# A change to a kernel

A Trainium2 kernel in raw Bass. Each change is traced through the code before it is run; then its result is given, and at the end why.

## The inputs

The reference program's inputs, by name, type and shape:

~~~text
L0_attn_x: float32 [1, 2048, 256]
L0_attn_q_a_w: float32 [682, 256]
L0_attn_q_a_ln: float32 [682]
L0_attn_q_b_w: float32 [2048, 682]
L0_attn_kv_a_w: float32 [96, 256]
L0_attn_kv_a_ln: float32 [32]
L0_attn_kv_b_w: float32 [3072, 32]
L0_attn_o_w: float32 [256, 2048]
L0_ffn_gate_w: float32 [256, 32]
L0_ffn_w_gate: float32 [32, 256, 176]
L0_ffn_w_up: float32 [32, 256, 176]
L0_ffn_w_down: float32 [32, 176, 256]
L0_ffn_sw_gate: float32 [256, 352]
L0_ffn_sw_up: float32 [256, 352]
L0_ffn_sw_down: float32 [352, 256]
L0_c: float32 [1, 256]
L0_wmod: float32 [256, 1536]
~~~

## The kernel

This version passes the check below. Parts that the changes do not touch are left out, as marked.

~~~python
from contextlib import ExitStack
import numpy as np
import concourse.bass as bass
from concourse import mybir
F32 = mybir.dt.float32
F32R = mybir.dt.float32r
F16 = mybir.dt.float16
I32 = mybir.dt.int32
U32 = mybir.dt.uint32
ALU = mybir.AluOpType
ACT = mybir.ActivationFunctionType
AX = mybir.AxisListType
ds = bass.ds
P = 128
S = 2048
D = 256
T = S // P
DK = D // P
# ... lines 19 to 21 left out
C = 32
# ... lines 23 to 26 left out
QR = 682
RT = -(-QR // P)
RL = QR - (RT - 1) * P
HC = H * C
QC = 512
E = 32
TOPK = 6
GROUPS = 4
EPG = E // GROUPS
M = 176
MH = M // 2
RW = D + 1 + TOPK
WIN = DK * 2 * M
WOUT = 2 * D
SLOT_TILES = S * TOPK // P + E
STEPS_V = 2 * 9
MX = T
SCALE = float(1.0 / np.sqrt(np.float32(QK)))
STEPS = 32
P_SCALE = 2.0 ** 14
C_SCALE = 16.0
CP = 64
# ... lines 49 to 51 left out
class Chain:
    def __init__(self, engine, semaphore):
        self.engine, self.semaphore, self.before, self.now = engine, semaphore, 0, 0
# ... lines 55 to 58 left out
    def mark(self, instruction):
        instruction.then_inc(self.semaphore, 1)
        self.now += 1
# ... lines 62 to 65 left out
        self.before, self.now = self.start + i * each, 0
    def leave(self, end, unit=1):
        assert self.now == self.each * unit, (self.now, self.each, unit)
        self.before, self.now = self.start + end * self.each, 0
def program(nc, a, out):
    top = ExitStack()
    with top:
        def sb(stack, name, cols, dt=F32, parts=P):
            return stack.enter_context(nc.sbuf_tensor(name, [parts, cols], dt))
        x = sb(top, "x", T * D)
        ident = sb(top, "ident", P)
        ones = sb(top, "ones", P)
# ... lines 78 to 83 left out
        ranked_dram = nc.dram_tensor("ranked_out", [SLOT_TILES * P + TOPK * S, D], F32, kind="Internal").ap()
        att = ExitStack()
        with att:
            hT = sb(att, "hT", DK * S)
            weff = sb(att, "weff", DK * H * KA)
            c_hi = sb(att, "c_hi", T * CP, F16)
            c_lo = sb(att, "c_lo", T * CP, F16)
# ... lines 91 to 96 left out
def mods_and_weights(nc, a, x, ident, ones, mod, wov, hT, weff, c_hi, c_lo, cosq, sinq, keys, cbar):
    st = ExitStack()
    with st:
        def sb(name, cols, dt=F32):
            return st.enter_context(nc.sbuf_tensor(name, [P, cols], dt))
        def pb(name):
            return st.enter_context(nc.psum_tensor(name, [P, 512], F32))
        def sem(name):
            return st.enter_context(nc.semaphore(name))
        QUARTERS = T // 4
        HALVES = 8
        BUFS = 3
        ccol = sb("ccol", 3 * DK)
        cwide = sb("cwide", DK * P)
        mscale = sb("mscale", 2 * DK)
        gate_sign = sb("gate_sign", D)
        wmod = sb("wmod", DK * 6 * D)
# ... lines 114 to 116 left out
        gram = sb("gram", DK * D)
        wkvT = sb("wkvT", DK * KA)
        lnkv = sb("lnkv", C)
        wkz = sb("wkz", H * C)
        wqb = [sb(f"wqb{n}", RT * D) for n in range(BUFS)]
        woT = cbar[:, 0:H * D]
        wv = cbar[:, H * D:H * D + H * C]
        ckv = cbar[:, 5120:5120 + T * KA]
        wqs = cbar[:, 5120 + T * KA:5120 + T * KA + RT * D]
# ... lines 126 to 132 stand in the diff
        rc = sb("rc", T)
        prod = sb("prod", DK * QC)
        root = sb("root", QC)
        kbuf = sb("kbuf", 4 * P)
# ... lines 137 to 139 left out
        caug = sb("caug", T * CP)
        kr_hi, kr_lo, kc_pair, kc_one = keys
        p_t = [pb("p_t0"), pb("p_t1")]
        p_k = pb("p_k")
        p_m = pb("p_m")
# ... lines 145 to 151 stand in the diff
        ld_qb = [sem(f"ld_qb{n}") for n in range(BUFS)]
        ld_rope = sem("ld_rope")
        ld_wk = sem("ld_wk")
        ld_ov = sem("ld_ov")
        consts = sem("consts")
# ... lines 157 to 159 left out
        silu_ready = sem("silu_ready")
        wide_ready = sem("wide_ready")
        col_mm = sem("col_mm")
        col_ready = sem("col_ready")
# ... lines 164 to 170 stand in the diff
        gram_ready = sem("gram_ready")
        h_ready = sem("h_ready")
        t_mm = sem("t_mm")
        ht_ready = sem("ht_ready")
# ... lines 175 to 181 stand in the diff
        sum_mm = sem("sum_mm")
        sum_ready = sem("sum_ready")
        sum_root = sem("sum_root")
        b_mm = sem("b_mm")
        b_used = sem("b_used")
        k_ready = sem("k_ready")
# ... lines 188 to 191 left out
        keys_ready = sem("keys_ready")
        lat_mm = sem("lat_mm")
        ov_mm = sem("ov_mm")
        ov_used = sem("ov_used")
# ... lines 196 to 212 stand in the diff
            sp.dma_start(wkz[:, :], a["wk"]).then_inc(ld_wk, 16)
            sp.dma_start(woT, a["woT"]).then_inc(ld_ov, 16)
            sp.dma_start(wv, a["wv"]).then_inc(ld_ov, 16)
            for g in range(BUFS, HALVES):
                sp.wait_ge(b_mm, g - BUFS + 1)
                sp.dma_start(wqb[g % BUFS][:, :], a["wqb"][g, :, :]).then_inc(ld_qb[g % BUFS], 16)
        @block.gpsimd
        def _(gp):
            step = Chain(gp, pool)
            step(gp.memset(ident[:, :], 0.0))
# ... lines 223 to 228 stand in the diff
            step(gp.memset(caug[:, :], 0.0))
            gp.memset(caug[:, :].rearrange("p (t n) -> p t n", t=T)[:, :, C:C + 1], 1.0).then_inc(consts, 1)
            for q in range(QUARTERS):
                base, rest = q % 2 * ROPE, (1 - q % 2) * ROPE
                cols = slice(q * QC, (q + 1) * QC)
                turned, kept = slice(base, base + ROPE), slice(rest, rest + C)
                gp.wait_ge(kraw_ready, q + 1)
                for part in (turned, slice(rest, rest + ROPE)):
                    gp.tensor_copy(kr_hi[part, cols], kraw[turned, :]).then_inc(hi_ready, 1)
                for b in range(2):
                    for tile in (kc_one, kc_pair):
                        gp.tensor_copy(tile[b * ROPE:b * ROPE + C, cols], kraw[kept, :]).then_inc(hi_ready, 1)
# ... lines 241 to 246 left out
                gp.sem_inc(keys_ready, 1)
        @block.scalar
        def _(act):
            w4 = weff[:, :].rearrange("p (k h n) -> p k h n", k=DK, n=KA)
            act.wait_ge(ld_c, 16)
            act.activation(ccol[:, DK:2 * DK], ccol[:, 0:DK], ACT.Exp, scale=-1.0).then_inc(exp_c, 1)
            act.wait_ge(ld_qa, 32)
# ... lines 254 to 263 stand in the diff
                    last = act.activation(hT[:, k * S + t * P:k * S + (t + 1) * P], p_t[t % 2][:, k * P:(k + 1) * P],
                                          ACT.Identity, bias=mscale[:, DK + k:DK + k + 1], scale=mscale[:, k:k + 1])
                last.then_inc(ht_ready, 1)
            def squares(q):
                act.wait_ge(kv_ready, q + 1)
                for t in range(4 * q, 4 * q + 4):
                    last = act.activation(junk[:, t * C:(t + 1) * C], ckv[:, t * KA + ROPE:(t + 1) * KA], ACT.Square,
                                          accum_out=ssq[:, t:t + 1])
                last.then_inc(squares_ready, 1)
            def keep_half(g):
                act.wait_ge(b_mm, g + 1)
                bank = p_b[(g + 1) % 2]
                if g < HALVES // 2:
                    act.copy(w4[:, :, 4 * g:4 * g + 4, 0:ROPE],
# ... lines 278 to 294 stand in the diff
        @block.vector
# ... lines 296 to 324 stand in the diff
                v.tensor_scalar(hbuf[:, t % 4 * D:(t % 4 + 1) * D], x[:, t * D:(t + 1) * D], mv[:, t * 2:t * 2 + 1],
                                rstd[:, t:t + 1], ALU.subtract, ALU.mult).then_inc(h_ready, 1)
            def keep_mods():
                for c in range(2):
# ... lines 329 to 334 stand in the diff
                    step(v.tensor_scalar(gate_sign[:, :], g, 0.0, 2.0, ALU.is_ge, ALU.mult))
                    step(v.tensor_scalar(gate_sign[:, :], gate_sign[:, :], -1.0, None, ALU.add))
                    step(v.tensor_tensor(g, g, gate_sign[:, :], ALU.mult))
                    step(v.scalar_tensor_tensor(out=g, in0=g, scalar=0.25, in1=gate_sign[:, :], op0=ALU.max,
                                                op1=ALU.mult))
# ... lines 340 to 348 stand in the diff
                    last = v.tensor_tensor(prod[:, m * QC:(m + 1) * QC], p_y[m][:, :],
                                           hT[:, m * S + q * QC:m * S + (q + 1) * QC], ALU.mult)
                last.then_inc(prod_ready, 1)
# ... lines 352 to 358 stand in the diff
                    v.wait_ge(k_mm, q)
                for j in range(4):
                    t = q * 4 + j
                    kb = kbuf[:, j * P:(j + 1) * P]
                    latent = ckv[:, t * KA + ROPE:(t + 1) * KA]
                    v.tensor_copy(kb[:, base:base + ROPE], ckv[:, t * KA:t * KA + ROPE])
                    v.scalar_tensor_tensor(out=caug[:, t * CP:t * CP + C], in0=latent, scalar=rc[:, t:t + 1], in1=lnkv[:, :],
                                           op0=ALU.mult, op1=ALU.mult)
# ... lines 367 to 378 stand in the diff
                step(last)
            def turn_keys(q):
                base, rest = q % 2 * ROPE, (1 - q % 2) * ROPE
                tok = slice(q // 2 * QC, (q // 2 + 1) * QC)
                turned = slice(base, base + ROPE)
# ... lines 384 to 386 left out
                for dst, from_ in ((base + HALF, base), (base, base + HALF)):
                    step.mark(v.tensor_tensor(rot_b[dst:dst + HALF, :], p_m[from_:from_ + HALF, :],
                                              sinq[from_:from_ + HALF, tok], ALU.mult))
                if q:
                    v.wait_ge(keys_ready, q)
                v.tensor_copy(kraw[rest:rest + C, :], p_m[rest:rest + C, :]).then_inc(k_used, 1)
# ... lines 393 to 414 stand in the diff
                                ALU.mult).then_inc(ov_used, 1)
        @block.tensor
        def _(pe):
            def gram_of_a():
                pe.wait_ge(ld_qa, 32)
                for m in range(DK):
                    for r in range(RT):
                        last = pe.matmul(p_b[0][:, m * D:(m + 1) * D], wqa[:, r * D + m * P:r * D + (m + 1) * P],
                                         wqa[:, r * D:(r + 1) * D], start=(r == 0), stop=(r == RT - 1),
                                         skip_group_check=True)
                last.then_inc(gram_mm, 1)
            def turn(t):
                pe.wait_ge(h_ready, t + 1)
                if t >= 2:
                    pe.wait_ge(ht_ready, t - 1)
                for k in range(DK):
                    last = pe.transpose(p_t[t % 2][:, k * P:(k + 1) * P],
                                        hbuf[:, t % 4 * D + k * P:t % 4 * D + (k + 1) * P], ident[:, :])
                last.then_inc(t_mm, 1)
            def keys_and_latents(t):
                q, j = t // 4, t % 4
                pe.wait_ge(ht_ready, t + 1)
                if q and j == 0:
                    pe.wait_ge(kv_ready, q)
                for k in range(DK):
                    last = pe.matmul(p_k[:, j * KA:(j + 1) * KA], hT[:, k * S + t * P:k * S + (t + 1) * P],
                                     wkvT[:, k * KA:(k + 1) * KA], start=(k == 0), stop=(k == DK - 1),
                                     skip_group_check=True)
                if j == 3:
# ... lines 444 to 451 stand in the diff
                        last = pe.matmul(p_y[m][:, :], gram[:, k * D + m * P:k * D + (m + 1) * P],
                                         hT[:, k * S + q * QC:k * S + (q + 1) * QC], start=(k == 0), stop=(k == DK - 1))
                last.then_inc(y_mm, 1)
            def sum_products(q):
                pe.wait_ge(prod_ready, q + 1)
                if q:
                    pe.wait_ge(k_used, q)
                else:
                    pe.wait_ge(col_ready, 1)
                for m in range(DK):
                    last = pe.matmul(p_m[:, :], ones[:, :], prod[:, m * QC:(m + 1) * QC], start=(m == 0), stop=(m == DK - 1))
                last.then_inc(sum_mm, 1)
            def turn_key_rows(q):
                pe.wait_ge(k_ready, q + 1)
                pe.wait_ge(sum_ready, q + 1)
                for j in range(4):
                    last = pe.transpose(p_m[:, j * P:(j + 1) * P], kbuf[:, j * P:(j + 1) * P], ident[:, :])
                last.then_inc(k_mm, 1)
            def half_group(g):
                bank, held = p_b[(g + 1) % 2], wqb[g % BUFS]
                pe.wait_ge(scaled, RT)
                pe.wait_ge(ld_qb[g % BUFS], 16 * (g // BUFS + 1))
                if g == 1:
                    pe.wait_ge(gram_ready, 1)
                if g >= 2:
                    pe.wait_ge(b_used, g - 1)
                for m in range(2):
                    for r in range(RT):
                        rows = slice(r * D + m * P, r * D + (m + 1) * P)
                        wide = slice(r * D, (r + 1) * D)
                        left, right = (wqs[:, rows], held[:, wide]) if g < HALVES // 2 else (held[:, rows], wqs[:, wide])
# ... lines 483 to 519 stand in the diff
                    h = 4 * g + j
# ... lines 521 to 526 stand in the diff
            for k in range(DK):
                for n in range(H // 2):
# ... lines 529 to 534 stand in the diff
        def sb(name, cols, dt=F32):
            return st.enter_context(nc.sbuf_tensor(name, [P, cols], dt))
        def pb(name, cols=QC):
            return st.enter_context(nc.psum_tensor(name, [P, cols], F32))
        def sem(name):
            return st.enter_context(nc.semaphore(name))
# ... lines 541 to 577 left out
        BEGUN = [[sum(len(MAX_AT[i][c]) for i in range(g)) for c in range(2)] for g in range(len(MAX_AT))]
        def plan(g, first=False, more=True, after=True):
            rounds, at, done, open_max = [], [0, 0], list(BEGUN[g]), [False, False]
# ... lines 581 to 613 left out
        block = st.enter_context(nc.Block())
        @block.sync
        def _(sp):
            rows = slots_dram.rearrange("(n p r) d -> n p (r d)", p=P, r=4)
            sp.wait_ge(zero_rows, 3)
            with sp.Fori(0, E * S // (4 * P) + 1) as n:
                sp.dma_start(rows[ds(n, 1), :, :].rearrange("a p n -> (a p) n"), zeros[:, :]).then_inc(zeroed, 16)
            gate, lower, limits, numbers, tokens, own, regions = routing
            for k in range(DK):
                sp.dma_start(gate[:, k * E:(k + 1) * E], a["gate"][k * P:(k + 1) * P, :]).then_inc(zeroed, 16)
            for name, tensor in (("lower", lower), ("limits", limits), ("numbers", numbers), ("tokens", tokens), ("own", own),
                                 ("regions", regions)):
                sp.dma_start(tensor[:, :], a[name]).then_inc(zeroed, 16)
            sp.wait_ge(zeroed, 16 * (E * S // (4 * P) + 1 + DK + 6))
        @block.gpsimd
        def _(gp):
            gp.memset(prob_scale[:, :], float(np.log(P_SCALE))).then_inc(zero_rows, 1)
            gp.wait_ge(zero_rows, 1)
            gp.memset(maxneg[:, :].bitcast(F32), 0.0).then_inc(zero_rows, 1)
            gp.wait_ge(zero_rows, 2)
            gp.memset(zeros[:, :], 0.0).then_inc(zero_rows, 1)
            with gp.Fori(0, H) as h:
                for s in range(STEPS):
                    n = h * STEPS + s
                    gp.wait_ge(p_ready, n + 3)
                    gp.wait_ge(o_mm, n + 1)
                    gp.tensor_tensor(prob_lo[s % NB][:, :], prob[s % 2][:, :], prob_hi[s % NB][:, :],
                                     ALU.subtract).then_inc(lo_ready, 1)
        @block.scalar
        def _(act):
            w3 = weff[:, :].rearrange("p (k n) -> p k n", k=DK)
            def copy_wq(h):
                wide = wq[:, :].rearrange("p (k n) -> p k n", k=DK)
                act.copy(wide[:, :, 0:ROPE], w3[:, :, ds(h * KA, ROPE)]).then_inc(wq_ready, 1)
                for n in range(2):
                    act.copy(wide[:, :, ROPE + n * C:ROPE + (n + 1) * C],
                             w3[:, :, ds(h * KA + ROPE, C)]).then_inc(wq_ready, 1)
            def head(h, more=True):
                for s in range(STEPS):
# ... lines 653 to 658 left out
                    act.activation(prob_hi[s % NB][:, :], p_s[s % 2][:, :], ACT.Exp, bias=prob_scale[:, :],
                                   scale=SCALE).then_inc(p_ready, 1)
# ... lines 661 to 713 left out
            def turn(half, h, use, bank):
                v.wait_ge(ring_mm, use + 1)
                src = bank[:, :].rearrange("p (b s n) -> p b s n", b=4, s=2)
                r = recip[:, :].rearrange("p (b s n) -> p b s n", b=4, s=2)
                step(v.reciprocal(r, src[:, :, :, C:C + 1]))
                dst = cbar[:, half * 8 * HC:(half + 1) * 8 * HC].rearrange("p (s b n) -> p b s n", s=2, b=4)
                v.tensor_tensor(dst[:, :, :, ds(h * C, C)], src[:, :, :, 0:C], r.to_broadcast([P, 4, 2, C]),
                                ALU.mult).then_inc(ring_used, 1)
                v.wait_ge(ring_used, use + 1 + RING)
# ... lines 723 to 762 left out
        def _(pe):
            for s, n in ((ring_used, RING), (p_ready, 2), (lo_ready, 2), (o_mm, NB), (o_copied, 1)):
                pe.sem_inc(s, n)
# ... lines 766 to 797 left out
            def turn(m, use, bank):
                pe.wait_ge(o_copied, m + 2)
                pe.wait_ge(ring_used, use + 1)
                for b in range(4):
                    last = pe.transpose(bank[:, b * P:(b + 1) * P], att_t[:, b * P:(b + 1) * P], ident[:, :])
                last.then_inc(ring_mm, 1)
            issued = {}
            def score(c, kt, part, m, half, rows_use):
# ... lines 806 to 815 left out
                done = pe.matmul(p_s[kt % 2][:, c * QC:(c + 1) * QC], kk[b, kt * P:(kt + 1) * P], qq[half][b, :],
                                 start=(part == 0), stop=(part == len(PARTS) - 1))
                if part == len(PARTS) - 1 and not first_of_two:
                    done.then_inc(s_mm, 1)
# ... lines 820 to 874 left out
            turn(2 * H - 1, use_of(2 * H - 1, "turn", more=False)[0] + 1, ring[-1 % RING])
def ffn(nc, a, x, ident, mod, wov, cbar, routing, slots_dram, ranked_dram, out):
    outer = ExitStack()
# ... lines 878 to 884 stand in the diff
        def sb(name, cols, dt=F32, parts=P):
            return st.enter_context(nc.sbuf_tensor(name, [parts, cols], dt))
        def pb(name):
            return st.enter_context(nc.psum_tensor(name, [P, 512], F32))
        def sem(name):
            return st.enter_context(nc.semaphore(name))
        U = 8
        UNITS = 2 * T
        PADG = 16
        PADE = E + 8
        GROUP = ((0, 2), (2, 8), (8, 16))
        gate, lower, limits, numbers, tokens, own, regions = routing
        ones = sb("ones2", P)
# ... lines 898 to 900 left out
        stats = sb("stats2", T * 6)
        mv = sb("mv2", T * 2)
        rstd = sb("rstd2", T)
# ... lines 904 to 944 left out
        bank = [pb(f"bank{n}") for n in range(8)]
        p_ct = p_g = bank[0:2]
        p_y = bank[2:4]
# ... lines 948 to 954 left out
        col_mm = sem("col_mm3")
        col_ready = sem("col_ready3")
# ... lines 957 to 960 left out
        var_ready = sem("var_ready3")
# ... lines 962 to 997 left out
        block = st.enter_context(nc.Block())
# ... lines 999 to 1002 left out
        def _(sp):
            for s, n in CREDIT.items():
                sp.sem_inc(s, n)
            for n in range(2):
                sp.dma_start(ws[n][:, :], a["experts"][E + n, :, :]).then_inc(ld_ws, 16)
            def load_weights(i, u):
                e = sp.value_load(tile_expert[0:1, ds(i + u, 1)], min_val=0, max_val=E - 1)
                sp.wait_ge(y_mm, i + u + 1)
# ... lines 1011 to 1068 left out
            def modulate(dst, src, done):
                for k in range(DK):
                    last = act.activation(dst[:, k * P:(k + 1) * P], src[:, k * P:(k + 1) * P], ACT.Identity,
                                          bias=mcol[:, DK + k:DK + k + 1], scale=mcol[:, k:k + 1])
                last.then_inc(done, 1)
# ... lines 1074 to 1344 left out
        def _(pe):
# ... lines 1346 to 1377 left out
            def positions(g):
# ... lines 1379 to 1392 left out
                pe.matmul(p_pos[:, first * E:last * E].rearrange("p (t e) -> p t e", e=E), ones[:, :],
                          wide(chosen_before[g][:, :], n), start=False, stop=True,
                          skip_group_check=True).then_inc(pos_mm, 1)
# ... lines 1396 to 1400 left out
            def spread_table():
                pe.wait_ge(spread_ready, 1)
                pe.matmul(p_l[:, 0:2 * P], ones[:, :], spread[:, :], start=True, stop=True).then_inc(spread_mm, 1)
# ... lines 1404 to 1406 left out
            last.then_inc(col_mm, 1)
            for t in range(2):
                turn_att(t)
            pe.wait_ge(col_ready, 1)
# ... lines 1411 to 1504 left out
            with pe.Fori(0, (SLOT_TILES - U) // U) as trip_no:
                i = trip_no * U
                for u in range(U):
# ... lines 1508 to 1514 stand in the diff
            return st.enter_context(nc.sbuf_tensor(name, [P, cols], dt))
# ... lines 1516 to 1527 stand in the diff
            ranks = ranked_dram[SLOT_TILES * P:SLOT_TILES * P + TOPK * S, :].rearrange("(j t p) d -> t p j d", j=TOPK, p=P)
            for t in range(T):
# ... lines 1530 to 1553 stand in the diff
    given = {n: np.asarray(v) for n, v in inputs.items()}
    f32 = np.float32
    pairs = np.concatenate([np.arange(0, ROPE, 2), np.arange(1, ROPE, 2)])
    qb = given["L0_attn_q_b_w"].reshape(H, QK, QR)
# ... lines 1558 to 1575 left out
    w_in = np.concatenate([given["L0_ffn_w_gate"], given["L0_ffn_w_up"]], axis=2)
    shared_in = np.stack([np.concatenate([sw_gate[:, i * M:(i + 1) * M], sw_up[:, i * M:(i + 1) * M]], axis=1)
                          for i in range(2)])
    w_in = np.concatenate([w_in, shared_in]).reshape(E + 2, DK, P, 2 * M).transpose(0, 2, 1, 3).reshape(E + 2, P, WIN)
# ... lines 1580 to 1615 left out
~~~

## The check

Each version is built for the chip and then run in the instruction-level simulator with its race detector on. The run must end, and the outputs must be finite and agree with the reference within bounds. A version can fail by a data race, a semaphore race, a deadlock, NaN or inf, wrong values, a read of memory that it has not written, or a refusal by the build. The simulator fills memory that was never written with NaN and refuses most reads of bytes that still belong to an earlier tile.

## Change 1, to the kernel above

~~~diff
--- before.py
+++ after.py
@@ -126,7 +126,7 @@
         hbuf = sb("hbuf", 4 * D)
         stats = sb("stats", T * 6)
         mv = sb("mv", T * 2)
-        var = sb("var", T)
+        eps = sb("eps", 2)
         rstd = sb("rstd", T)
         junk = sb("junk", T * C)
         ssq = sb("ssq", T)
@@ -145,7 +145,8 @@
         p_y = [pb("p_y0"), pb("p_y1")]
         p_b = [pb("p_b0"), pb("p_b1")]
         ld_c = sem("ld_c")
-        ld_x = sem("ld_x")
+        ld_x = [sem("ld_x0"), sem("ld_x1")]
+        ld_col = sem("ld_col")
         ld_mod = sem("ld_mod")
         ld_kv = sem("ld_kv")
         ld_qa = sem("ld_qa")
@@ -164,7 +165,7 @@
         mod_mm = sem("mod_mm")
         mod_used = sem("mod_used")
         stats_ready = sem("stats_ready")
-        var_ready = sem("var_ready")
+        rstd_log = sem("rstd_log")
         rstd_ready = sem("rstd_ready")
         scaled = sem("scaled")
         gram_mm = sem("gram_mm")
@@ -175,7 +176,7 @@
         kv_mm = sem("kv_mm")
         kv_ready = sem("kv_ready")
         squares_ready = sem("squares_ready")
-        mean_ready = sem("mean_ready")
+        rc_log = sem("rc_log")
         rc_root = sem("rc_root")
         y_mm = sem("y_mm")
         prod_ready = sem("prod_ready")
@@ -196,17 +197,22 @@
         block = st.enter_context(nc.Block())
         @block.sync
         def _(sp):
+            x3 = x[:, :].rearrange("p (t d) -> p t d", t=T)
+            x_in = a["x"].rearrange("(t p) d -> p t d", p=P)
+            w3 = wmod[:, :].rearrange("p (k n) -> p k n", k=DK)
+            w_in = a["wmod"].rearrange("(k p) n -> p k n", p=P)
             sp.dma_start(ccol[:, 0:DK], a["c"]).then_inc(ld_c, 16)
-            sp.dma_start(x[:, :].rearrange("p (t d) -> p t d", t=T),
-                         a["x"].rearrange("(t p) d -> p t d", p=P)).then_inc(ld_x, 16)
-            sp.dma_start(wmod[:, :].rearrange("p (k n) -> p k n", k=DK),
-                         a["wmod"].rearrange("(k p) n -> p k n", p=P)).then_inc(ld_mod, 16)
             sp.dma_start(wqa[:, :], a["wqa"]).then_inc(ld_qa, 16)
             sp.dma_start(lnq[:, :], a["lnq"]).then_inc(ld_qa, 16)
+            sp.dma_start(x3[:, 0:4, :], x_in[:, 0:4, :]).then_inc(ld_x[0], 16)
+            sp.dma_start(w3[:, :, 0:2 * D], w_in[:, :, 0:2 * D]).then_inc(ld_col, 16)
             sp.dma_start(wkvT[:, :].rearrange("p (k n) -> p k n", k=DK),
                          a["wkvT"].rearrange("(k p) n -> p k n", p=P)).then_inc(ld_kv, 16)
             sp.dma_start(lnkv[:, :], a["lnkv"]).then_inc(ld_kv, 16)
-            for g in range(BUFS):
+            sp.dma_start(wqb[0][:, :], a["wqb"][0, :, :]).then_inc(ld_qb[0], 16)
+            sp.dma_start(x3[:, 4:T, :], x_in[:, 4:T, :]).then_inc(ld_x[1], 16)
+            sp.dma_start(w3[:, :, 2 * D:6 * D], w_in[:, :, 2 * D:6 * D]).then_inc(ld_mod, 16)
+            for g in range(1, BUFS):
                 sp.dma_start(wqb[g][:, :], a["wqb"][g, :, :]).then_inc(ld_qb[g], 16)
             sp.dma_start(cosq[:, :], a["cos"]).then_inc(ld_rope, 16)
             sp.dma_start(sinq[:, :], a["sin"]).then_inc(ld_rope, 16)
@@ -223,6 +229,8 @@
             step(gp.affine_select(out=ident[:, :], in_=ident[:, :], compare_op=ALU.not_equal, fill=1.0,
                                   base=0, pattern=[[-1, P]], channel_multiplier=1))
             step(gp.memset(ones[:, :], 1.0))
+            step(gp.memset(eps[:, 0:1], 1e-6))
+            step(gp.memset(eps[:, 1:2], 1e-5))
             for c in range(2):
                 step(gp.memset(kc_one[c * ROPE + C:c * ROPE + KR, :].bitcast(F32), 1.0))
             step(gp.memset(kbuf[:, :], 0.0))
@@ -254,10 +262,13 @@
             for r in range(RT):
                 act.activation(wqs[:, r * D:(r + 1) * D], wqa[:, r * D:(r + 1) * D], ACT.Copy,
                                scale=lnq[:, r:r + 1]).then_inc(scaled, 1)
-            act.wait_ge(var_ready, 1)
-            act.activation(rstd[:, :], var[:, :], ACT.Sqrt).then_inc(rstd_ready, 1)
-            act.wait_ge(gram_mm, 1)
-            act.copy(gram[:, :], p_b[0][:, :]).then_inc(gram_ready, 1)
+            act.wait_ge(consts, 1)
+            def rstd_of(n, tiles):
+                act.wait_ge(stats_ready, (4, T)[n] + n + 1)
+                act.activation(rstd[:, tiles], mv[:, :].rearrange("p (t n) -> p t n", n=2)[:, tiles, 1], ACT.Ln,
+                               bias=eps[:, 1:2]).then_inc(rstd_log, 1)
+                act.wait_ge(rstd_log, n + 1)
+                act.activation(rstd[:, tiles], rstd[:, tiles], ACT.Exp, scale=-0.5).then_inc(rstd_ready, 1)
             def modulate(t):
                 act.wait_ge(t_mm, t + 1)
                 for k in range(DK):
@@ -278,17 +289,32 @@
                              bank[:, :].rearrange("p (k h n) -> p k h n", k=DK, n=ROPE)).then_inc(b_used, 1)
                 else:
                     act.copy(turned_nope[:, (g - 4) * 512:(g - 3) * 512], bank[:, :]).then_inc(b_used, 1)
+            rstd_of(0, slice(0, 4))
+            act.wait_ge(gram_mm, 1)
+            act.copy(gram[:, :], p_b[0][:, :]).then_inc(gram_ready, 1)
             act.wait_ge(col_ready, 1)
+            modulate(0)
+            modulate(1)
             for q in range(QUARTERS):
-                for j in range(4):
-                    modulate(4 * q + j)
+                modulate(4 * q + 2)
+                modulate(4 * q + 3)
                 squares(q)
-                act.wait_ge(mean_ready, q + 1)
-                act.activation(rc[:, 4 * q:4 * q + 4], rc[:, 4 * q:4 * q + 4], ACT.Sqrt).then_inc(rc_root, 1)
+                four = rc[:, 4 * q:4 * q + 4]
+                act.wait_ge(squares_ready, q + 1)
+                act.activation(four, ssq[:, 4 * q:4 * q + 4], ACT.Ln, bias=eps[:, 0:1], scale=1.0 / C).then_inc(rc_log, 1)
+                act.wait_ge(rc_log, q + 1)
+                act.activation(four, four, ACT.Exp, scale=-0.5).then_inc(rc_root, 1)
+                if q == 0:
+                    rstd_of(1, slice(4, T))
                 keep_half(2 * q)
+                act.wait_ge(sum_mm, q + 1)
+                act.activation(root[:, :], p_m[:, :], ACT.Ln, bias=eps[:, 0:1], scale=1.0 / QR).then_inc(sum_ready, 1)
                 act.wait_ge(sum_ready, q + 1)
-                act.activation(root[:, :], root[:, :], ACT.Sqrt).then_inc(sum_root, 1)
+                act.activation(root[:, :], root[:, :], ACT.Exp, scale=-0.5).then_inc(sum_root, 1)
                 keep_half(2 * q + 1)
+                if q + 1 < QUARTERS:
+                    modulate(4 * q + 4)
+                    modulate(4 * q + 5)
             for k in range(DK):
                 act.wait_ge(lat_mm, k + 1)
                 act.copy(w4[:, k, :, ROPE:KA], p_y[k][:, :].rearrange("p (h n) -> p h n", n=C))
@@ -296,29 +322,19 @@
         def _(v):
             step = Chain(v, dve)
             v.wait_ge(exp_c, 1)
-            v.wait_ge(consts, 1)
             step(v.tensor_scalar(ccol[:, DK:2 * DK], ccol[:, DK:2 * DK], 1.0, None, ALU.add))
             step(v.reciprocal(ccol[:, 2 * DK:3 * DK], ccol[:, DK:2 * DK]))
             step(v.tensor_tensor(ccol[:, 2 * DK:3 * DK], ccol[:, 2 * DK:3 * DK], ccol[:, 0:DK], ALU.mult))
             v.sem_inc(silu_ready, 1)
-            for k in range(DK):
-                v.tensor_scalar(cwide[:, k * P:(k + 1) * P], ones[:, :], ccol[:, 2 * DK + k:2 * DK + k + 1], None,
-                                ALU.mult).then_inc(wide_ready, 1)
-            v.wait_ge(ld_x, 16)
-            with v.Fori(0, T) as t:
-                v.bn_stats(stats[:, ds(t * 6, 6)], x[:, ds(t * D, D)]).then_inc(stats_ready, 1)
-            v.wait_ge(stats_ready, T)
-            for t in range(T):
-                last = v.bn_aggr(mv[:, t * 2:(t + 1) * 2], stats[:, t * 6:(t + 1) * 6])
-            step(last)
-            v.tensor_scalar(var[:, :], mv[:, :].rearrange("p (t n) -> p t n", n=2)[:, :, 1], 1e-5, None,
-                            ALU.add).then_inc(var_ready, 1)
-            v.wait_ge(col_mm, 1)
-            v.tensor_copy(mscale[:, DK:2 * DK], p_m[:, DK:2 * DK])
-            step(v.tensor_scalar(mscale[:, 0:DK], p_m[:, 0:DK], 1.0, None, ALU.add))
-            v.sem_inc(col_ready, 1)
-            v.wait_ge(rstd_ready, 1)
-            step(v.reciprocal(rstd[:, :], rstd[:, :]))
+            def moments(n, tiles):
+                v.wait_ge(ld_x[n], 16)
+                for t in tiles:
+                    v.bn_stats(stats[:, t * 6:(t + 1) * 6], x[:, t * D:(t + 1) * D]).then_inc(stats_ready, 1)
+                v.wait_ge(stats_ready, tiles[-1] + 1 + n)
+                for t in tiles:
+                    last = v.bn_aggr(mv[:, t * 2:(t + 1) * 2], stats[:, t * 6:(t + 1) * 6])
+                last.then_inc(stats_ready, 1)
+                v.wait_ge(stats_ready, tiles[-1] + 2 + n)
             def norm(t):
                 if t >= 4:
                     v.wait_ge(t_mm, t - 3)
@@ -329,6 +345,7 @@
                     v.wait_ge(mod_mm, c + 1)
                     v.tensor_copy(mod[:, (c + 1) * 512:(c + 2) * 512], p_y[c][:, :]).then_inc(mod_used, 1)
                 v.wait_ge(mod_used, 2)
+            def change_mods():
                 step(v.tensor_scalar(mod[:, 4 * D:5 * D], mod[:, 4 * D:5 * D], 1.0, None, ALU.add))
                 for part in (2, 5):
                     g = mod[:, part * D:(part + 1) * D]
@@ -340,9 +357,6 @@
             def latents(q):
                 v.wait_ge(kv_mm, q + 1)
                 v.tensor_copy(ckv[:, 4 * q * KA:4 * (q + 1) * KA], p_k[:, 0:4 * KA]).then_inc(kv_ready, 1)
-                v.wait_ge(squares_ready, q + 1)
-                v.tensor_scalar(rc[:, 4 * q:4 * q + 4], ssq[:, 4 * q:4 * q + 4], 1.0 / C, 1e-6, ALU.mult,
-                                ALU.add).then_inc(mean_ready, 1)
             def products(q):
                 v.wait_ge(y_mm, q + 1)
                 for m in range(DK):
@@ -352,7 +366,6 @@
             def key_rows(q):
                 base, rest = q % 2 * ROPE, (1 - q % 2) * ROPE
                 v.wait_ge(rc_root, q + 1)
-                step(v.reciprocal(rc[:, 4 * q:4 * q + 4], rc[:, 4 * q:4 * q + 4]))
                 v.wait_ge(kv_ready, q + 1)
                 v.wait_ge(ld_kv, 32)
                 if q:
@@ -367,12 +380,8 @@
                     last = v.scalar_tensor_tensor(out=kb[:, rest:rest + C], in0=latent, scalar=rc[:, t:t + 1], in1=lnkv[:, :],
                                                   op0=ALU.mult, op1=ALU.mult)
                 last.then_inc(k_ready, 1)
-            def mean_square(q):
-                v.wait_ge(sum_mm, q + 1)
-                v.tensor_scalar(root[:, :], p_m[:, :], 1.0 / QR, 1e-6, ALU.mult, ALU.add).then_inc(sum_ready, 1)
             def scale_tokens(q):
                 v.wait_ge(sum_root, q + 1)
-                step(v.reciprocal(root[:, :], root[:, :]))
                 for k in range(DK):
                     tok = hT[:, k * S + q * QC:k * S + (q + 1) * QC]
                     last = v.tensor_tensor(tok, tok, root[:, :], ALU.mult)
@@ -393,22 +402,39 @@
                 v.wait_ge(k_used, q + 1)
                 step.settle()
                 v.tensor_tensor(kraw[turned, :], rot_a[turned, :], rot_b[turned, :], ALU.add).then_inc(kraw_ready, 1)
+            moments(0, range(4))
+            v.wait_ge(rstd_ready, 1)
             for t in range(4):
                 norm(t)
-            keep_mods()
+            v.wait_ge(col_mm, 1)
+            step.mark(v.tensor_copy(mscale[:, DK:2 * DK], p_m[:, DK:2 * DK]))
+            step(v.tensor_scalar(mscale[:, 0:DK], p_m[:, 0:DK], 1.0, None, ALU.add))
+            v.sem_inc(col_ready, 1)
+            v.wait_ge(consts, 1)
+            for k in range(DK):
+                v.tensor_scalar(cwide[:, k * P:(k + 1) * P], ones[:, :], ccol[:, 2 * DK + k:2 * DK + k + 1], None,
+                                ALU.mult).then_inc(wide_ready, 1)
+            moments(1, range(4, T))
             for q in range(QUARTERS):
                 latents(q)
                 products(q)
                 key_rows(q)
                 if q + 1 < QUARTERS:
+                    if q == 0:
+                        v.wait_ge(rstd_ready, 2)
                     for j in range(4):
                         norm(4 * q + 4 + j)
-                mean_square(q)
+                else:
+                    v.wait_ge(k_ready, QUARTERS)
+                    step(v.tensor_scalar(c_hi[:, :], caug[:, :], C_SCALE, None, ALU.mult))
+                    v.scalar_tensor_tensor(out=c_lo[:, :], in0=caug[:, :], scalar=C_SCALE, in1=c_hi[:, :], op0=ALU.mult,
+                                           op1=ALU.subtract)
                 scale_tokens(q)
+                if q == 0:
+                    keep_mods()
+                if q == 1:
+                    change_mods()
                 turn_keys(q)
-            step(v.tensor_scalar(c_hi[:, :], caug[:, :], C_SCALE, None, ALU.mult))
-            v.scalar_tensor_tensor(out=c_lo[:, :], in0=caug[:, :], scalar=C_SCALE, in1=c_hi[:, :], op0=ALU.mult,
-                                   op1=ALU.subtract)
             for g in range(4):
                 v.wait_ge(ov_mm, g + 1)
                 v.tensor_tensor(wov[:, g * D:(g + 1) * D], p_t[g % 2][:, 0:D], mod[:, 2 * D:3 * D],
@@ -444,8 +470,8 @@
                     last.then_inc(kv_mm, 1)
             def quadratic(q):
                 pe.wait_ge(gram_ready, 1)
-                pe.wait_ge(mod_used, 2)
                 if q:
+                    pe.wait_ge(mod_used, 2)
                     pe.wait_ge(prod_ready, q)
                 for m in range(DK):
                     for k in range(DK):
@@ -483,37 +509,26 @@
                         last = pe.matmul(bank[:, m * D:(m + 1) * D], left, right, start=(r == 0), stop=(r == RT - 1),
                                          skip_group_check=True)
                 last.then_inc(b_mm, 1)
-            pe.wait_ge(silu_ready, 1)
-            pe.wait_ge(ld_mod, 16)
-            for n, part in enumerate((1, 1, 0, 0)):
-                for k in range(DK):
-                    c = k * 6 * D + part * D + n % 2 * P
-                    last = pe.matmul(p_m[:, n:n + 1], wmod[:, c:c + P], ccol[:, 2 * DK + k:2 * DK + k + 1],
-                                     start=(k == 0), stop=(k == DK - 1), skip_group_check=True)
-            last.then_inc(col_mm, 1)
-            pe.wait_ge(wide_ready, DK)
-            for c in range(2):
-                for k in range(DK):
-                    last = pe.matmul(p_y[c][:, :], cwide[:, k * P:(k + 1) * P],
-                                     wmod[:, k * 6 * D + (c + 1) * 512:k * 6 * D + (c + 2) * 512],
-                                     start=(k == 0), stop=(k == DK - 1))
-                last.then_inc(mod_mm, 1)
-            gram_of_a()
-            pe.wait_ge(ld_kv, 32)
-            for q in range(QUARTERS):
-                for j in range(4):
-                    turn(4 * q + j)
-                    if j:
-                        keys_and_latents(4 * q + j - 1)
-                keys_and_latents(4 * q + 3)
-                quadratic(q)
-                half_group(2 * q)
-                sum_products(q)
-                half_group(2 * q + 1)
-                turn_key_rows(q)
-            pe.wait_ge(ld_ov, 32)
-            pe.wait_ge(ht_ready, T)
-            for g in range(4):
+            def columns():
+                pe.wait_ge(silu_ready, 1)
+                pe.wait_ge(ld_col, 16)
+                for n, part in enumerate((1, 1, 0, 0)):
+                    for k in range(DK):
+                        c = k * 6 * D + part * D + n % 2 * P
+                        last = pe.matmul(p_m[:, n:n + 1], wmod[:, c:c + P], ccol[:, 2 * DK + k:2 * DK + k + 1],
+                                         start=(k == 0), stop=(k == DK - 1), skip_group_check=True)
+                last.then_inc(col_mm, 1)
+            def wide_mods():
+                pe.wait_ge(ld_mod, 16)
+                pe.wait_ge(wide_ready, DK)
+                pe.wait_ge(prod_ready, 1)
+                for c in range(2):
+                    for k in range(DK):
+                        last = pe.matmul(p_y[c][:, :], cwide[:, k * P:(k + 1) * P],
+                                         wmod[:, k * 6 * D + (c + 1) * 512:k * 6 * D + (c + 2) * 512],
+                                         start=(k == 0), stop=(k == DK - 1))
+                    last.then_inc(mod_mm, 1)
+            def out_weights(g):
                 if g >= 2:
                     pe.wait_ge(ov_used, g - 1)
                 for j in range(4):
@@ -521,6 +536,32 @@
                     last = pe.matmul(p_t[g % 2][C * j:C * (j + 1), 0:D], wv[:, h * C:(h + 1) * C],
                                      woT[:, h * D:(h + 1) * D], start=True, stop=True)
                 last.then_inc(ov_mm, 1)
+            gram_of_a()
+            columns()
+            pe.wait_ge(consts, 1)
+            turn(0)
+            turn(1)
+            pe.wait_ge(ld_kv, 32)
+            for q in range(QUARTERS):
+                for j in range(4):
+                    keys_and_latents(4 * q + j)
+                    if j < 2:
+                        turn(4 * q + j + 2)
+                quadratic(q)
+                half_group(2 * q)
+                sum_products(q)
+                if q == 0:
+                    wide_mods()
+                if q + 1 < QUARTERS:
+                    half_group(2 * q + 1)
+                    turn(4 * q + 4)
+                    turn(4 * q + 5)
+                turn_key_rows(q)
+            half_group(HALVES - 1)
+            pe.wait_ge(ld_ov, 32)
+            pe.wait_ge(ht_ready, T)
+            out_weights(0)
+            out_weights(1)
             pe.wait_ge(ld_wk, 16)
             pe.wait_ge(b_used, HALVES)
             pe.wait_ge(prod_ready, QUARTERS)
@@ -529,6 +570,8 @@
                     last = pe.matmul(p_y[k][:, n * 2 * C:(n + 1) * 2 * C], turned_nope[:, n * D + k * P:n * D + (k + 1) * P],
                                      wkz[:, n * 2 * C:(n + 1) * 2 * C], start=True, stop=True, skip_group_check=True)
                 last.then_inc(lat_mm, 1)
+            out_weights(2)
+            out_weights(3)
 def attention(nc, hT, weff, c_hi, c_lo, cosq, sinq, keys, ident, a, routing, slots_dram, cbar):
     st = ExitStack()
     with st:
@@ -878,7 +921,7 @@
     with outer:
         weight = outer.enter_context(nc.sbuf_tensor("weight", [P, T * 8], F32))
         mixture(nc, a, x, ident, mod, wov, cbar, routing, weight, slots_dram, ranked_dram)
-        combine(nc, x, weight, ranked_dram, out)
+        combine(nc, x, ident, weight, ranked_dram, out)
 def mixture(nc, a, x, ident, mod, wov, cbar, routing, weight, slots_dram, ranked_dram):
     st = ExitStack()
     with st:
@@ -1508,7 +1551,7 @@
                     trip(i, u, i * (16 // U) + 16)
             for u in range(U):
                 trip(SLOT_TILES - U, u, 16 * (SLOT_TILES // U), U - 1 - u)
-def combine(nc, x, weight, ranked_dram, out):
+def combine(nc, x, ident, weight, ranked_dram, out):
     st = ExitStack()
     with st:
         def sb(name, cols, dt=F32):
@@ -1516,12 +1559,20 @@
         def sem(name):
             return st.enter_context(nc.semaphore(name))
         B = 8
+        SETS = 3
+        BANKS = 4
         got = [sb(f"got{n}", TOPK * D) for n in range(B)]
+        diag = [sb(f"diag{n}", TOPK * P) for n in range(SETS)]
+        bank = [st.enter_context(nc.psum_tensor(f"sum{n}", [P, 512], F32)) for n in range(BANKS)]
         loaded = [sem(f"loaded{n}") for n in range(B)]
         done = [sem(f"done5{n}") for n in range(B)]
+        diag_ready = sem("diag_ready5")
+        sum_mm = sem("sum_mm5")
+        added = sem("added5")
         written = sem("written5")
         vec = sem("vec5")
-        ours = range(T)
+        on_vector = [t for t in range(T) if t % 3 == 1]
+        on_array = [t for t in range(T) if t % 3 != 1]
         block = st.enter_context(nc.Block())
         @block.sync
         def _(sp):
@@ -1530,24 +1581,49 @@
                 if t >= B:
                     sp.wait_ge(done[t % B], 1)
                 sp.dma_start(got[t % B][:, :].rearrange("p (j d) -> p j d", j=TOPK), ranks[t, :, :, :]).then_inc(loaded[t % B], 16)
+            for t in range(T):
+                sp.wait_ge(done[t % B], t // B + 1)
+                sp.dma_start(out[t * P:(t + 1) * P, :], x[:, t * D:(t + 1) * D]).then_inc(written, 16)
+            sp.wait_ge(written, 16 * T)
         @block.scalar
         def _(act):
-            for t in range(T):
-                act.wait_ge(done[t % B], t // B + 1)
-                act.dma_start(out[t * P:(t + 1) * P, :], x[:, t * D:(t + 1) * D]).then_inc(written, 16)
-            act.wait_ge(written, 16 * T)
+            for n, t in enumerate(on_array):
+                if n >= SETS:
+                    act.wait_ge(sum_mm, n - SETS + 1)
+                for j in range(TOPK):
+                    last = act.activation(diag[n % SETS][:, j * P:(j + 1) * P], ident[:, :], ACT.Copy,
+                                          scale=weight[:, t * 8 + j:t * 8 + j + 1])
+                last.then_inc(diag_ready, 1)
         @block.vector
         def _(v):
             step = Chain(v, vec)
-            for t in ours:
+            for t in range(T):
                 xt = x[:, t * D:(t + 1) * D]
-                v.wait_ge(loaded[t % B], 16 * (t // B + 1))
+                if t in on_vector:
+                    v.wait_ge(loaded[t % B], 16 * (t // B + 1))
+                    for j in range(TOPK):
+                        sum_j = v.scalar_tensor_tensor(out=xt, in0=got[t % B][:, j * D:(j + 1) * D],
+                                                       scalar=weight[:, t * 8 + j:t * 8 + j + 1], in1=xt, op0=ALU.mult, op1=ALU.add)
+                        if j < TOPK - 1:
+                            step(sum_j)
+                    sum_j.then_inc(done[t % B], 1)
+                else:
+                    n = on_array.index(t)
+                    v.wait_ge(sum_mm, n + 1)
+                    step(v.tensor_tensor(xt, bank[n % BANKS][:, 0:D], xt, ALU.add))
+                    v.sem_inc(added, 1)
+                    v.sem_inc(done[t % B], 1)
+        @block.tensor
+        def _(pe):
+            for n, t in enumerate(on_array):
+                pe.wait_ge(diag_ready, n + 1)
+                pe.wait_ge(loaded[t % B], 16 * (t // B + 1))
+                if n >= BANKS:
+                    pe.wait_ge(added, n - BANKS + 1)
                 for j in range(TOPK):
-                    sum_j = v.scalar_tensor_tensor(out=xt, in0=got[t % B][:, j * D:(j + 1) * D],
-                                                   scalar=weight[:, t * 8 + j:t * 8 + j + 1], in1=xt, op0=ALU.mult, op1=ALU.add)
-                    if j < TOPK - 1:
-                        step(sum_j)
-                sum_j.then_inc(done[t % B], 1)
+                    last = pe.matmul(bank[n % BANKS][:, 0:D], diag[n % SETS][:, j * P:(j + 1) * P],
+                                     got[t % B][:, j * D:(j + 1) * D], start=(j == 0), stop=(j == TOPK - 1))
+                last.then_inc(sum_mm, 1)
 def kernel(**inputs):
     import concourse.bacc as bacc
     from concourse.bass_utils import run_bass_kernel_spmd
~~~

### Trace

**Step 1, hunks in order.**
- `var` (16 columns) becomes `eps` (2).
- `ld_x` becomes two semaphores and `ld_col` is added; `rstd_log` and `rc_log` replace `var_ready` and `mean_ready`.
- sync: `x` and `wmod` loads are split and reordered.
- gpsimd: two memsets of `eps`.
- scalar: Ln then Exp replaces Sqrt for `rstd`, `rc`, `root`; `modulate` is pipelined across quarters.
- vector: `moments`, reciprocals removed, `keep_mods` and `change_mods` moved into quarters 0 and 1, `c_hi`/`c_lo` moved earlier.
- tensor: gram first, `wide_mods` after the first `sum_products`, turns run two ahead, `out_weights` split around the latent matmuls.
- `combine`: 11 of 16 tiles are summed on the array through `diag` and four PSUM banks; output DMAs move to sync.

**Step 2, split loads.** `columns` uses parts 1 and 0, so columns 0:512 of each k, which is `w3[:, :, 0:2 * D]` on `ld_col`. `wide_mods` uses 512:1536, which is `2 * D:6 * D` on `ld_mod`. `moments(0)` reads x tiles 0..3 under `ld_x[0]`, `moments(1)` tiles 4..15 under `ld_x[1]`. Each semaphore carries one DMA of 16, so a full count means all landed, as the Trainium skill's DMA page asks. The ranges match.

**Step 3, statistics.** Do the counts fit? `moments(0)`: four `bn_stats` give 4, wait is 3+1+0=4, the last `bn_aggr` gives 5, wait 5. `moments(1)`: twelve more give 17, wait 15+1+1=17, then 18, wait 18. `rstd_of` waits 4+0+1=5 and 16+1+1=18. Only the vector queue increments, and it stands at each count before going on. The in-place Exp waits `rstd_log` n+1, which covers the read after write on one engine. `norm(0)` waits `rstd_ready` 1, `norm(4)` waits 2.

**Step 4, eps and formula.** `eps` is written before the last `consts` increment, and scalar waits `consts` 1 before `rstd_of(0)`. Exp of -0.5·Ln(v+eps) is the reciprocal root, so the removed reciprocals of `rstd`, `rc` and `root` are accounted for. The eps columns match: 1e-5 for variance, 1e-6 for `rc` and `root`. Scales 1/C and 1/QR are carried over. A [P, 1] bias and a PSUM input are legal on ScalarE.

**Step 5, removed vector wait on `consts`.** Who needs it now? Before the new `v.wait_ge(consts, 1)` the vector touches only `ccol`, `stats`, `mv`, `hbuf` and `mscale`, none memset by gpsimd. `ones`, `kbuf` and `caug` come after it. The tensor queue waits `consts` before `turn(0)`'s `ident`.

**Step 6, quarter 0 for a cycle.** PE: gram, columns, turns 0 and 1, then latents 0 (`ht_ready` 1), turn 2 (`h_ready` 3, `ht_ready` 1), latents 1, turn 3, latents 2, 3. Scalar: `rstd_of(0)`, gram copy, `col_ready`, modulate 0..3, `squares(0)` on `kv_ready` 1. Vector: norms 0..3, `mscale`, `cwide`, `moments(1)`, `latents(0)`. Nothing in `moments(1)` waits on PE. Scalar then makes `rc_root` 1 and runs `rstd_of(1)`, already satisfiable. Vector norms 4..7 wait `t_mm` 1..4, all from turns 0..3. PE `sum_products(0)` needs `prod_ready` 1 and `col_ready` 1. `turn(4)` and `turn(5)` need `h_ready` 5 and 6; `turn_key_rows(0)` follows. Vector waits `sum_root` 1, then `mod_mm` 2, both from work ahead of that. No cycle.

**Step 7, middle and last quarter.** At q=1, `quadratic` waits `mod_used` 2, supplied by `keep_mods` after `scale_tokens(0)`; `sum_products(1)` waits `k_used` 1 from `turn_keys(0)`. Norms 8..11 wait `t_mm` 5..8, turns 4..7. `half_group(3)` waits `b_used` 2, kept by scalar. At q=3 turns 14 and 15 end the sequence; group 7 follows `turn_key_rows(3)` and scalar's `keep_half(7)` waits `b_mm` 8. Groups issued are 0..7 in order. This terminates.

**Step 8, PSUM sharing.** `p_m`: vector reads the columns before `col_ready`; scalar's Ln reads after `sum_mm` q+1; `turn_key_rows` overwrites only after `sum_ready` q+1, now posted by that Ln; the next sum waits `k_used`. `p_y`: could `wide_mods` overwrite y before products read it? `pe.wait_ge(prod_ready, 1)` stands in front, and `quadratic(1)` waits `mod_used` 2. The final latent matmuls wait `prod_ready` 4. `p_t`: `out_weights(0)` and `(1)` wait `ht_ready` 16; 2 and 3 wait `ov_used` 1 and 2. `p_b[0]`: `half_group(1)` waits `gram_ready`.

**Step 9, SBUF reuse.** `root`: the Ln of quarter q+1 needs `sum_mm` q+2, hence `products(q+1)`, issued after `step(last)` in `scale_tokens(q)` has waited. `prod` of q+1 follows `sum_root` q+1. `hbuf` slot t%4 is guarded by `t_mm` t-3. hT of a quarter is scaled only after its quadratic, through `sum_mm` and `sum_root`. `c_hi` follows `k_ready` 4, which covers the in-order `caug` writes; `c_lo` follows a `step`. `change_mods` at q=1 precedes the `wov` products.

**Step 10, `combine` array path.** `on_array` is 0,2,3,5,6,8,9,11,12,14,15. `diag` set n%3 is rewritten after `sum_mm` n-2, i.e. matmul n-3 finished. Bank n%4 is rewritten after `added` n-3, posted after the add's `step`. For n=4 (t=6) the wait is `added` 1. `diag.T @ got` gives weight[p]·got[p], six terms accumulated from start to stop in 256 fp32, inside one bank. The diagonal is ident scaled by a per-partition [P, 1], legal on ScalarE, as `lnq` already is.

**Step 11, `combine` loads and output.** `got` slot t%8 reloads after `done` 1; for array tiles `done` follows the add, which follows `sum_mm`, so PE has finished reading. Each `done` reaches 2 over 16 tiles, matching `t // B + 1`. Sync's output loop starts after all loads are issued, and those need only tiles 0..7 finished. PE at t=8 needs `loaded[0]` 32, which needs tile 0 only. `sem_inc` on `done` comes after the completed `step`, so the output DMA reads finished x.

**Step 12, space.** `diag` adds 3·768·4=9216 bytes per partition; `combine` has 49152 bytes of `got` with the mixture's buffers released. Four banks fit in eight once that stack has closed.

**Step 13, weighing.** No wait lacks a source and no reuse lacks a guard. The riskiest new access is `wide_mods` writing `p_y` between quadratics; `pe.wait_ge(prod_ready, 1)` and `mod_used` 2 close it. Chain's call body and some loads are left out, which leaves a small doubt. The forecast is a pass.

Verdict before the run: it passes the check (chance of passing: 86 in 100).

### Result

The version passed the check. It also gave the right result on a Trainium2 chip.

## Why change 1 passed

A near version failed with a data race:

~~~text
RaceCondition: Single-core race (core 0)
READ(caug) without proper synchronization with prior op WRITE(caug) which is DVE instruction #137, but this READ is only synchronized with DVE instructions through #133.
Prior Instruction I-535 : DVE TensorScalarPtr out=[dt.float32@caug_set+768:[[1024, 128], [1, 32]]] in=[dt.float32@cbar_set+6336:[[8192, 128], [1, 32]], dt.float32@rc_set+12:[[16, 128], [1, 1]], dt.float32@lnkv_set:[[32, 128], [1, 32]]] op0=AluOpType.mult reverse0=False op1=AluOpType.mult reverse1=False apply_transpose=False is_tensor_scalar_addr=False is_scalar_tensor_tensor=True is_tensor_tensor_scan=False negate_second_output=False 
[cut]
~~~

From that version to this one (the hunks that bear on the fault; 4 others are left out):

~~~diff
--- before.py
+++ after.py
@@ -426,4 +426,5 @@
                         norm(4 * q + 4 + j)
                 else:
+                    v.wait_ge(k_ready, QUARTERS)
                     step(v.tensor_scalar(c_hi[:, :], caug[:, :], C_SCALE, None, ALU.mult))
                     v.scalar_tensor_tensor(out=c_lo[:, :], in0=caug[:, :], scalar=C_SCALE, in1=c_hi[:, :], op0=ALU.mult,
~~~

The easiest break was the moved read of `caug`. `key_rows(3)` writes `caug` for tiles 12 to 15, and the `c_hi` and `c_lo` instructions now read it straight afterwards on the same engine. `v.wait_ge(k_ready, QUARTERS)` keeps this right: `last.then_inc(k_ready, 1)` sits on the final `kb` write of each `key_rows`, behind the `caug` writes, so a value of 4 covers them.

The near version's `else:` branch lacked that wait. Its message names a WRITE to `caug_set+768` with `rc_set+12`; 12 × `CP` is 768, so this is tile 12, the first of the last quarter. It is DVE instruction #137, while the read was synchronized only through #133. The reading instruction is cut, but likely the `c_hi` `tensor_scalar`.

The deciding rule comes from the message, and the Trainium skill's VectorE page agrees that the pipeline drain after each op does not make it safe: in this check a VectorE read of what VectorE itself just wrote needs a semaphore wait or an explicit drain. In the earlier kernel the read stood after `turn_keys(3)`, behind `step(last)` of `scale_tokens` and `v.wait_ge(k_used, q + 1)`. The four other hunks are not printed here. The near version on a chip: not run.

The trace in hindsight. The forecast was right. Step 9 decided it: "`c_hi` follows `k_ready` 4, which covers the in-order `caug` writes", which is exactly the line the near version lacked, although step 13 ranked `wide_mods` as riskier.

One false step, harmless. Step 5 says that before the `consts` wait the vector "touches only `ccol`, `stats`, `mv`, `hbuf` and `mscale`"; it also reads `x` and `rstd` in `norm` and `p_m` in the `mscale` copies. None of these is in the printed gpsimd memsets, so its conclusion stands.

The recounted waits, the 11 array tiles, 9216 and 49152 bytes hold. Wherever `step` closes a hazard (steps 9 to 11) the trace relied on Chain's left-out call body; the pass settles that doubt for this version.

To carry over. When a VectorE read is moved up to just behind the VectorE instructions that write its operand, check that a semaphore wait reaching the last of those writes stands in front of it, since waits passed at the old place no longer serve.
